# A change to a kernel

A Trainium2 kernel in raw Bass. Each change is traced through the code before it is run; then its result is given, and at the end why.

## The inputs

From the reference program:

~~~python
kernel_name = 'mk_xattn_ffn_d1_seqx_r8_2cee23'
~~~

The reference program's inputs, by name, type and shape:

~~~text
x: float32 [128, 64, 128]
ctx_1024: float32 [128, 64, 128]
mask_BxS2_bk0: bool [128, 64]
L0_xattn_Wq: float32 [128, 128]
L0_xattn_bq: float32 [128]
L0_xattn_Wk: float32 [128, 128]
L0_xattn_bk: float32 [128]
L0_xattn_Wv: float32 [128, 128]
L0_xattn_bv: float32 [128]
L0_xattn_Wo: float32 [128, 128]
L0_xattn_bo: float32 [128]
L0_ffn_wg1: float32 [128, 32]
L0_ffn_bg1: float32 [32]
L0_ffn_wg2: float32 [32, 8]
L0_ffn_w_in: float32 [8, 128, 256]
L0_ffn_w_out: float32 [8, 256, 128]
~~~

## The kernel

This version passes the check below. Parts that the changes do not touch are left out, as marked.

~~~python
import math
from contextlib import ExitStack
import numpy as np
import concourse.bass as bass
from concourse import mybir
F32 = mybir.dt.float32
F16 = mybir.dt.float16
U8 = mybir.dt.uint8
U32 = mybir.dt.uint32
ALU = mybir.AluOpType
ACT = mybir.ActivationFunctionType
AX = mybir.AxisListType.X
P = 128
B, L, D = 128, 64, 128
H = 16
DH = D // H
HH = H // 2
E, HID, G = 8, 256, 32
N = B * L
NT = N // P
U = 4
NS = NT // U
# ... lines 23 to 27 left out
VB = 32
J = H // 2
KTOP = 2
PAIRS = [(a, b) for a in range(E) for b in range(a + 1, E)]
NP = len(PAIRS)
BLK = P
REG = N + BLK
NB = (N + NP * (BLK - 1)) // BLK
EARLY = 13
NA = 24
assert NB <= P and NA * BLK <= EARLY * U * P - NP * (BLK - 1)
# ... lines 39 to 42 left out
X1, GATE, TOK = D, 2 * D, 2 * D + E
RW = 2 * D + E + 1
ROUND = float(3 << 22)
CH = 9
CNT = 4
RING = 5
RR = 4
RR_X = 6
GB = 4
GROUPS = [(p, b, min(GB, PART_OF[p] + NBS[p] - b)) for p in range(2) for b in range(PART_OF[p], PART_OF[p] + NBS[p], GB)]
PADS_BEFORE = (4, 5)
# ... lines 54 to 60 stand in the diff
    half = D // 2
    periods = np.float32(1.0) / np.float32(10000.0) ** (np.arange(half, dtype=np.float32) / np.float32(half))
    angles = np.arange(L, dtype=np.float32)[:, None] * periods[None, :].astype(np.float32)
    return np.stack([np.sin(angles), np.cos(angles)], axis=-1).reshape(L, D).astype(np.float32)
def build(nc, x, ctxT, mask, wqT, bq, wkT, bk, wvT, bv, woT, bo, wg1, bg1, wg2, w_in, w_out, out):
    pe_c = nc.inline_tensor(np.ascontiguousarray(position_encodings().T), name="pe_t")
    ident_c = nc.inline_tensor(np.eye(P, dtype=np.float32), name="ident")
    q_of_row = np.arange(P) % L
    causal_c = nc.inline_tensor(
        np.where(np.arange(L)[None, :] > q_of_row[:, None], -NEG_A, 0.0).astype(np.float32), name="causal")
    spread_c = nc.inline_tensor((NEG_B * np.eye(P)).astype(np.float16), name="mask_spread")
    ones_cols = np.zeros((P, 2, VB), np.float32)
    for j in range(2):
        for p in range(2):
            o = (2 * j + p) * DH
            ones_cols[p * L:(p + 1) * L, j, o:o + DH] = 1.0
    ones_cols = ones_cols.reshape(P, 2 * VB)
    ones_c = nc.inline_tensor(ones_cols, name="value_ones")
    tri_c = nc.inline_tensor((np.arange(P)[:, None] < np.arange(P)[None, :]).astype(np.float16), name="before")
    first_of, second_of = (np.array([q[i] for q in PAIRS], np.float32) for i in range(2))
# ... lines 81 to 88 stand in the diff
        "row": row_no,
        "token": tile_no * P + row_no,
    }
    fields = {k: np.broadcast_to(np.asarray(v, np.float32), (P, np.shape(v)[-1])) for k, v in fields.items()}
    ends = np.cumsum([v.shape[1] for v in fields.values()])
    place = {k: slice(int(e) - v.shape[1], int(e)) for (k, v), e in zip(fields.items(), ends)}
    NR = int(ends[-1])
    routing_c = nc.inline_tensor(np.ascontiguousarray(np.concatenate(list(fields.values()), axis=1)), name="routing")
    region_c = nc.inline_tensor(np.ascontiguousarray(fields["first"][:, 0:NP]), name="region_starts")
    next_c = nc.inline_tensor(np.ascontiguousarray(fields["to_next"]), name="expert_steps")
    padding = np.zeros((BLK, RW), np.float32)
    padding[:, TOK] = N + np.arange(BLK)
# ... lines 101 to 103 left out
    with ExitStack() as ctx:
        def sb(name, shape, dt=F32):
            return ctx.enter_context(nc.sbuf_tensor(name, shape, dt))
        def sem(name):
            return ctx.enter_context(nc.semaphore(name))
        bank = [ctx.enter_context(nc.psum_tensor(f"bank{i}", [P, 512], F32)) for i in range(4)]
# ... lines 110 to 115 left out
        bq_scaled = sb("bq_scaled", [P, 1])
        bv_s, bo_s = sb("bv_s", [P, 1]), sb("bo_s", [P, D])
        bvb_s, cvec = sb("bvb_s", [P, P]), sb("cvec", [P, D])
        pe_s, ident = sb("pe_s", [P, L]), sb("ident_s", [P, P])
        causal = sb("causal_s", [P, L])
        ones_s = sb("ones_s", [P, 2 * VB])
# ... lines 122 to 129 stand in the diff
        ctx_k = sb("ctx_k", [P, U * P])
        negmask = sb("negmask", [P, 2, 2 * U, L], F16)
        spread_s = sb("spread_s", [P, P], F16)
        stat1, mv1, rstd1 = sb("stat1", [P, U, 6]), sb("mv1", [P, U, 2]), sb("rstd1", [P, U])
        xn = sb("xn", [P, U, D])
        minus_half, eps_s = sb("minus_half", [P, U]), sb("eps_s", [P, U])
# ... lines 136 to 146 left out
        onT = sb("onT", [P, 2, P])
        stat2, mv2 = sb("stat2", [P, U, 6]), sb("mv2", [P, U, 2])
        var2, rstd2, shift2 = sb("var2", [P, U]), sb("rstd2", [P, U]), sb("shift2", [P, U])
        rows = sb("rows", [P, RR, U, RW])
        xt2 = sb("xt2", [P, U * P])
        hid_s = sb("hid_s", [P, P])
# ... lines 153 to 170 stand in the diff
        (s_zero, s_stat, s_xn, s_cp, s_neg, s_xt, s_xTs, s_k, s_kev, s_q, s_qev, s_v, s_vev, s_kz,
         s_sc, s_bqs, s_max, s_sub, s_exp, s_pt, s_ptev, s_pv, s_rden, s_norm, s_y, s_xres, s_res, s_bvb, s_cv, s_cvec, s_r1, s_st1, s_cv_ps, s_va1, s_mh) = (sem(n) for n in (
             "zeroed", "ln1_stats", "xn_ready", "ctx_k_ready", "negmask_ready", "xT_in_psum", "xT_ready",
             "k_in_psum", "k2_ready", "q_in_psum", "q2_ready", "v_in_psum", "vx_ready", "kx_zeroed",
             "scores_in_psum", "bq_scaled", "row_max", "scores_shifted", "probs_ready", "pt_in_psum",
             "pt_ready", "pv_in_psum", "rden_ready", "o_normed", "y_in_psum", "x_res_ready", "x1_ready",
             "bv_spread", "cvec_in_psum", "cvec_ready", "ln1_rstd", "ln1_bn", "bias_in_psum",
             "ln1_var_eps", "minus_half_set"))
        s_kx = [sem(f"keys_spread{i}") for i in range(2)]
        KXD = 16 * 2 * HH
        s_wg2z = sem("wg2_zeroed")
        s_w2, s_w3 = sem("attention_constants_in"), sem("routing_constants_in")
# ... lines 183 to 192 left out
        expert_oh = sb("expert_oh", [P, NB, 2, E])
        wi_all, wo = sb("wi_all", [P, E, HID]), sb("wo", [P, E, 2, D])
# ... lines 195 to 198 left out
        gtmp, gate = sb("gtmp", [P, 2, E]), sb("gate", [P, RH, 2])
# ... lines 200 to 202 left out
        s_tab, s_of, s_used, s_spread, s_tabp, s_tabd, s_wo, s_cum, s_tails, s_pad = (sem(n) for n in (
            "table_chain", "bins_found", "first_part_taken", "table_spread", "table_in_psum", "tables_ready", "expert_weights_in", "cum_zeroed",
            "tails_ready", "padding_stored"))
        s_xb = [sem(f"rows_loaded{i}") for i in range(RX)]
        s_wi = sem("w_in_copied")
        s_ysc = [sem(f"out_rows_scattered{i}") for i in range(RY)]
        s_tok, s_part = (sem(n) for n in ("token_rows_ready", "first_expert_added"))
        (s_bt, s_bte, s_up, s_gl, s_dn, s_gm, s_gt, s_yb) = (sem(n) for n in (
            "block_transposed", "xbT_ready", "up_in_psum", "gelu_ready", "down_in_psum", "gate_masked", "gate_picked",
            "yb_ready"))
        TBK, UBK, DBK, TABLE = [SA, SB], [PTA, PTB], [XB, W0], [W0, W1]
        def runs(s, lo=0, hi=NS - 1):
            return not isinstance(s, int) or lo <= s <= hi
        with nc.Block() as block:
            @block.sync
            def _(sp):
                def load_ctx(s):
                    sp.dma_start(ctx_in[:, s % RING, :], ctxT[:, s * (U * P):(s + 1) * (U * P)]).then_inc(s_cx[s % RING], 16)
                def load_x(s):
                    if s >= RR_X:
                        sp.wait_ge(s_res, U * (s - RR_X + 1))
# ... lines 224 to 247 left out
                for dst, src in ((wg1_s[:, :], wg1), (tri_s[:, :], tri_c.ap()), (run_s[:, :], region_c.ap()),
                                 (routing[:, :], routing_c.ap()),
# ... lines 250 to 275 left out
                def pad_regions(bins):
                    for first in range(bins.start, bins.stop, NP // 4):
                        _, values = nc.values_load_multi_w_load_instructions(
                            tails[0:1, first:first + NP // 4], engines=[mybir.EngineType.SP], min_val=0, max_val=ROWS - BLK,
                            skip_runtime_bounds_check_because="made on the chip by counting into existing regions")
                        for k in range(NP // 4):
                            start = (first + k) * REG
                            at = nc.s_assert_within(values[k], start, start + N,
                                                    skip_runtime_bounds_check_because="a region holds all tokens")
                            sp.dma_start(rows_d[bass.ds(at, BLK), :].rearrange("(a r) w -> a (r w)", a=16),
                                         pad_c.ap().rearrange("(a r) w -> a (r w)", a=16)).then_inc(s_pad, 16)
                def load_group(g):
                    p, first, n = GROUPS[g]
                    if first == PART_OF[p]:
                        sp.wait_ge(s_tabd, 3 * p + 1)
                    _, values = nc.values_load_multi_w_load_instructions(
                        row_table[0:1, first:first + n], engines=[mybir.EngineType.SP], min_val=0, max_val=ROWS - BLK,
                        skip_runtime_bounds_check_because="made on the chip from block numbers of existing regions")
                    if first == PART_OF[p]:
                        if p:
                            sp.wait_ge(s_pad, 16 * (NP + 1))
                        for i in range(RR):
                            sp.wait_ge(s_scat[i], 16 * U * len(range(i, NS if p else EARLY, RR)))
                    for k in range(n):
                        b = first + k
# ... lines 301 to 304 left out
                for g in range(len(GROUPS)):
                    if g in PADS_BEFORE:
                        if g == PADS_BEFORE[0]:
                            sp.wait_ge(s_tails, 1)
                        half = PADS_BEFORE.index(g)
# ... lines 310 to 314 left out
            def _(pe):
                def t_x(s):
                    pe.wait_ge(s_xn, s + 1)
                    for u in range(U):
                        last = nc.tensor.transpose(W0[:, u * P:(u + 1) * P], xn[:, u, :], ident[:, :])
                    last.then_inc(s_xt, 1)
# ... lines 321 to 326 left out
                def project_v(s):
                    pe.wait_ge(s_cx[s % RING], 16 * (s // RING + 1))
                    pe.wait_ge(s_qev, s + 1)
                    for u in range(U):
                        last = nc.tensor.matmul(W0[:, u * P:(u + 1) * P], ctx_in[:, s % RING, u * P:(u + 1) * P], wv_s[:, :],
                                                start=True, stop=True)
                    last.then_inc(s_v, 1)
                def scores(t, u, par, i=0, first=False):
                    if u == 0:
                        pe.wait_ge(s_kx[par], KXD * (i + 1))
                    if not first:
# ... lines 338 to 345 left out
                    for half in range(2):
                        r = slice(half * 64, half * 64 + 64)
                        for b in range(2):
                            last = nc.tensor.matmul(S_bank[half][b * L:(b + 1) * L, :].rearrange("p (h k) -> p h k", k=L),
                                                    spread_s[r, r], negmask[r, par, 2 * u + b, :].unsqueeze(1).broadcast_to([L, HH, L]),
                                                    start=False, stop=True)
                    last.then_inc(s_sc, 1)
                def transpose_probs(t, u):
                    pr = sm[:, u % 2, :, :].rearrange("p h k -> p (h k)")
                    for j in range(J):
                        if j == 0:
                            pe.wait_ge(s_exp, t + 1)
                        last = nc.tensor.transpose(PT_bank[j // 4][:, (j % 4) * P:(j % 4 + 1) * P],
                                                   pr[:, j * P:(j + 1) * P], ident[:, :])
                    last.then_inc(s_pt, 1)
                def values(t, u):
# ... lines 362 to 372 left out
                    for j in range(2):
                        for g in range(J // 2):
                            last = nc.tensor.matmul(XB[g * VB:(g + 1) * VB, P:2 * P],
                                                    ones_s[:, j * VB:(j + 1) * VB], pt[:, 2 * g + j, :],
                                                    start=False, stop=(j == 1), skip_group_check=True)
                    last.then_inc(s_pv, 1)
                def project_o(t):
                    if t:
                        pe.wait_ge(s_res, t)
                    pe.wait_ge(s_norm, t + 1)
                    nc.tensor.matmul(YB[:, 0:P], onT[:, t % 2, :], wo_s[:, :], start=True, stop=True).then_inc(s_y, 1)
# ... lines 384 to 399 left out
                def transpose_rows(r):
                    pe.wait_ge(s_xn2, r + 1)
                    for u in range(U):
                        last = nc.tensor.transpose(W1[:, u * P:(u + 1) * P], rows[:, r % RR, u, 0:D], ident[:, :])
                    last.then_inc(s_rt, 1)
                def gate_hidden(r):
                    pe.wait_ge(s_rte, r + 1)
                    for u in range(U):
                        last = nc.tensor.matmul(W1[u * G:(u + 1) * G, 0:P], wg1_s[:, :], xt2[:, u * P:(u + 1) * P],
                                                start=True, stop=True)
                    last.then_inc(s_rg, 1)
                def gate_logits(r):
                    pe.wait_ge(s_rge, r + 1)
                    nc.tensor.matmul(YB[:, 256:256 + U * E], hid_s[:, :], wg2_s[:, :, :].rearrange("p u e -> p (u e)"),
                                     start=True, stop=True).then_inc(s_rl, 1)
                def rank_tokens(r):
                    pe.wait_ge(s_sel, r + 1)
                    o, n = 288, 288 + U * NP
                    nc.tensor.matmul(YB[:, o:n], tri_s[:, :], sel16[:, :, :].rearrange("p u e -> p (u e)"),
                                     start=True, stop=False, skip_group_check=True)
                    for k in range(1, U):
                        nc.tensor.matmul(YB[:, o + k * NP:n], ones16[:, :],
                                         sel16[:, 0:U - k, :].rearrange("p u e -> p (u e)"),
                                         start=False, stop=False, skip_group_check=True)
                    for u in range(U):
                        last = nc.tensor.matmul(YB[:, n:n + NP], ones16[:, :], sel16[:, u, :],
                                                start=False, stop=(u == U - 1), skip_group_check=True)
                    last.then_inc(s_rank, 1)
                def turn_table(p):
                    pe.wait_ge(s_spread, p + 1)
                    for k in range(3):
                        last = nc.tensor.transpose(TABLE[p][:, k * P:(k + 1) * P], spread_out[:, k, :], ident[:, :])
                    last.then_inc(s_tabp, 1)
                def body(s, i, par):
                    for u in range(U):
# ... lines 435 to 450 left out
                                pe.wait_ge(s_neg, s + 2)
                            scores(t + 2, (u + 2) % U, par if u < 2 else 1 - par, i if u < 2 else i + par)
                        if u == 0 and runs(s, 2):
                            if runs(s, 0, NS - 2):
                                pe.wait_ge(s_kev, s + 2)
# ... lines 456 to 462 stand in the diff
                        values(t, u)
                        if before:
                            if u > 1 or runs(s, 1):
                                pe.wait_ge(s_res, t - 1)
# ... lines 467 to 489 stand in the diff
                        transpose_rows(NS - 1)
                        pe.wait_ge(s_lsh, NS - 1)
                        rank_tokens(NS - 2)
                    if b == 5:
                        gate_hidden(NS - 1)
                    if b == 7:
                        pe.wait_ge(s_pch, CNT * (NS - 2) + 2)
                        gate_logits(NS - 1)
                    if b == 10:
                        pe.wait_ge(s_lsh, NS)
                        rank_tokens(NS - 1)
                    if b == 13:
                        turn_table(1)
                def experts_of(g):
                    p, first, n = GROUPS[g]
                    if first == PART_OF[p]:
                        pe.wait_ge(s_tabd, 3 * p + 2)
                    _, values = nc.values_load_multi_w_load_instructions(
                        expert_table[0:1, first:first + n, :].rearrange("p b c -> p (b c)"),
                        engines=[mybir.EngineType.PE], min_val=0, max_val=E - 1,
                        skip_runtime_bounds_check_because="made on the chip, zero and one for blocks that hold no rows")
# ... lines 511 to 516 left out
                def up(b):
# ... lines 518 to 521 left out
                    for j in range(2):
                        for c in range(2):
                            last = nc.tensor.matmul(UBK[b % 2][:, (2 * j + c) * BLK:(2 * j + c + 1) * BLK],
                                                    wi[:, b % RH, j, c * P:(c + 1) * P], xbT[:, b % RH, :],
                                                    start=True, stop=True)
                    last.then_inc(s_up, 1)
                def down(b, experts):
# ... lines 529 to 531 left out
                    for j in range(2):
                        for c in range(2):
                            last = nc.tensor.matmul(DBK[b % 2][:, j * D:(j + 1) * D], hb[:, b % RH, 2 * j + c, :],
                                                    wo[:, bass.ds(experts[j], 1), c, :].rearrange("p e d -> p (e d)"),
                                                    start=(c == 0), stop=(c == 1))
                    last.then_inc(s_dn, 1)
                pe.wait_ge(s_wo, 32)
                pe.wait_ge(s_tabd, 3)
                for g, (p, first, n) in enumerate(GROUPS):
                    experts = experts_of(g)
                    if g == 0:
                        pe.wait_ge(s_sub, NT)
# ... lines 544 to 546 left out
                    for b in range(first, first + n):
# ... lines 548 to 551 left out
                        down(b, experts[2 * (b - first):2 * (b - first) + 2])
                        last_gates(b)
            @block.scalar
            def _(act):
# ... lines 556 to 562 left out
                def v_evac(s):
# ... lines 564 to 567 left out
                    for b in range(2):
                        for p in range(2):
                            o = b * VB + p * DH
                            last = nc.scalar.activation(vx[p * 64:p * 64 + 64, s % 2, :, :, o:o + DH],
                                                        src[b * 64:b * 64 + 64, :, :, p, :], ACT.Copy)
                    last.then_inc(s_vev, 1)
# ... lines 574 to 583 left out
                def ln1_norm(s):
                    act.wait_ge(s_r1, s + 1)
                    for u in range(U):
                        last = nc.scalar.activation(xn[:, u, :], x_in[:, s % RR_X, u, :], ACT.Identity,
                                                    bias=shift1[:, u:u + 1], scale=rstd1[:, u:u + 1])
                    last.then_inc(s_xn, 1)
                def ln2_norm(r):
                    act.wait_ge(s_r2, r + 1)
                    for u in range(U):
                        last = nc.scalar.activation(rows[:, r % RR, u, 0:D], rows[:, r % RR, u, X1:X1 + D], ACT.Identity,
                                                    bias=shift2[:, u:u + 1], scale=rstd2[:, u:u + 1])
                    last = nc.scalar.activation(rows[:, r % RR, :, TOK], token_rows[:, r * U:(r + 1) * U], ACT.Copy)
                    last.then_inc(s_xn2, 1)
# ... lines 597 to 665 left out
                def experts_of(g):
                    p, first, n = GROUPS[g]
                    if first == PART_OF[p]:
                        act.wait_ge(s_tabd, 3 * p + 2)
                    _, values = nc.values_load_multi_w_load_instructions(
                        expert_table[0:1, first:first + n, :].rearrange("p b c -> p (b c)"),
                        engines=[mybir.EngineType.Activation], min_val=0, max_val=E - 1,
                        skip_runtime_bounds_check_because="made on the chip, zero and one for blocks that hold no rows")
                    return values
                def copy_w_in(b, experts):
                    if b >= RH:
                        act.wait_ge(s_up, b - RH + 1)
                    for j in range(2):
                        nc.scalar.copy(wi[:, b % RH, j, :],
                                       wi_all[:, bass.ds(experts[j], 1), :].rearrange("p e h -> p (e h)")
                                       ).then_inc(s_wi, 1)
                act.wait_ge(s_wo, 32)
                for g, (p, first, n) in enumerate(GROUPS):
                    experts = experts_of(g)
                    for b in range(first, first + n):
# ... lines 686 to 688 left out
                        copy_w_in(b, experts[2 * (b - first):2 * (b - first) + 2])
# ... lines 690 to 692 left out
            def _(dve):
                def ln1_stats(s):
                    dve.wait_ge(s_x[s % RING], 16 * (s // RING + 1))
                    for u in range(U):
                        last = nc.vector.bn_stats(stat1[:, u, :], x_in[:, s % RR_X, u, :])
                    last.then_inc(s_st1, 1)
                def ln1_variance():
                    for u in range(U):
                        last = nc.vector.bn_aggr(mv1[:, u, :], stat1[:, u, :])
                    last.then_inc(s_stat, 1)
                def x_evac(s):
                    dve.wait_ge(s_xt, s + 1)
                    nc.vector.tensor_tensor(xT[:, :].rearrange("p (b k) -> p b k", k=L),
                                            W0[:, :].rearrange("p (b k) -> p b k", k=L),
                                            pe_s[:, :].unsqueeze(1).broadcast_to([P, 2 * U, L]), ALU.add
                                            ).then_inc(s_xTs, 1)
                def make_mask(s, par):
                    dve.wait_ge(s_m[s % RING], 16 * (s // RING + 1))
                    nc.vector.scalar_tensor_tensor(out=negmask[:, par, :, :], in0=mask_in[:, s % RING, :, :], scalar=-NEG_A,
                                                   in1=causal[:, :].unsqueeze(1).broadcast_to([P, 2 * U, L]),
                                                   op0=ALU.mult, op1=ALU.min).then_inc(s_neg, 1)
                def row_maxima(t):
                    dve.wait_ge(s_sc, t + 1)
                    nc.vector.reduce_max(smax[:, :], S2[:, :].rearrange("p (h k) -> p h k", k=L), AX).then_inc(s_max, 1)
                def subtract_maxima(t, u):
                    dve.wait_ge(s_max, t + 1)
                    nc.vector.tensor_tensor(sm[:, u % 2, :, :], S2[:, :].rearrange("p (h k) -> p h k", k=L),
                                            smax[:, :].unsqueeze(2).broadcast_to([P, H, L]), ALU.subtract
                                            ).then_inc(s_sub, 1)
                def normalise(t):
                    if t > 1:
                        dve.wait_ge(s_y, t - 1)
# ... lines 725 to 727 left out
                    nc.vector.tensor_tensor(onT[:, t % 2, :], XB[:, 0:P], rden[:, :], ALU.mult).then_inc(s_norm, 1)
                def residual(t):
                    dve.wait_ge(s_y, t + 1)
                    dve.wait_ge(s_xres, t // U + 1)
                    s, u = t // U, t % U
                    if u == 0 and runs(s, RR):
                        dve.wait_ge(s_scat[s % RR], 16 * U * (s // RR))
                    nc.vector.tensor_tensor(rows[:, s % RR, u, X1:X1 + D], YB[:, 0:P], x_in[:, s % RR_X, u, :], ALU.add
                                            ).then_inc(s_res, 1)
                def ln2_stats(r):
                    dve.wait_ge(s_res, 4 * r + 4)
                    for u in range(U):
                        last = nc.vector.bn_stats(stat2[:, u, :], rows[:, r % RR, u, X1:X1 + D])
                    last.then_inc(s_st2, 1)
                def ln2_variance():
                    for u in range(U):
                        last = nc.vector.bn_aggr(mv2[:, u, :], stat2[:, u, :])
                    last.then_inc(s_mv2, 1)
                def wide(v):
                    return v[:, :].unsqueeze(2).broadcast_to([P, U, E])
                def take_logits(r):
                    logits = YB[:, 256:256 + U * E].rearrange("p (u e) -> p u e", e=E)
                    dve.wait_ge(s_rl, r + 1)
                    nc.vector.reduce_max(r_max[:, :], logits, AX).then_inc(s_ch, 1)
                    dve.wait_ge(s_ch, r * CH + 1)
                    if r:
                        dve.wait_ge(s_rex, r)
                    nc.vector.tensor_tensor(lg[:, :, :], logits, wide(r_max), ALU.subtract).then_inc(s_lsh, 1)
                def gate_probs(r):
                    def link(n, ins):
                        ins.then_inc(s_ch, 1)
                        dve.wait_ge(s_ch, r * CH + n)
# ... lines 760 to 765 stand in the diff
                        nc.vector.max(largest[:, u, :], probs[:, u, :]).then_inc(s_ch, 1)
                    dve.wait_ge(s_ch, r * CH + 8)
                    nc.vector.tensor_copy(two_largest[:, :, 0:KTOP], largest[:, :, 0:KTOP]).then_inc(s_ch, 1)
                def select(r):
                    for u in range(U):
# ... lines 771 to 790 stand in the diff
                    nc.vector.tensor_tensor(rank[:, :, :], YB[:, 288:288 + U * NP].rearrange("p (u e) -> p u e", e=NP),
                                            run.unsqueeze(1).broadcast_to([P, U, NP]), ALU.add
                                            ).then_inc(s_pch, 1)
                    dve.wait_ge(s_pch, CNT * r + 1)
                    nc.vector.tensor_tensor(run, YB[:, 288 + U * NP:288 + (U + 1) * NP], run, ALU.add
                                            ).then_inc(s_pch, 1)
                def positions(r):
                    dve.wait_ge(s_pch, CNT * r + 2)
                    nc.vector.tensor_tensor(rank[:, :, :], rank[:, :, :], sel16[:, :, :], ALU.mult).then_inc(s_pch, 1)
                    dve.wait_ge(s_pch, CNT * r + 3)
                    nc.vector.reduce_sum(pos_f[:, :], rank[:, :, :], AX).then_inc(s_pch, 1)
                    dve.wait_ge(s_pch, CNT * r + 4)
                    nc.vector.tensor_copy(pos[:, r % RR, :], pos_f[:, :]).then_inc(s_pos, 1)
                LINKS = 13
                def blocks_of_bins(p):
                    done = LINKS * p
                    nc.vector.tensor_tensor(count[:, :], run_s[:, :], first_row[:, 0:NP], ALU.subtract).then_inc(s_tab, 1)
                    nc.vector.tensor_tensor(apart[:, :], first_row[:, 1:NP + 1], first_row[:, 0:NP], ALU.subtract
                                            ).then_inc(s_tab, 1)
                    dve.wait_ge(s_tab, done + 1)
                    nc.vector.tensor_scalar(blocks_f[:, 0, :], count[:, :], 1.0 / BLK, (BLK - 1) / (2.0 * BLK) * (1 if p else -1),
                                            ALU.mult, ALU.add).then_inc(s_tab, 1)
# ... lines 813 to 818 left out
                    nc.vector.scalar_tensor_tensor(out=to_next[:, 0, :], in0=cum[:, 0, LEAD:LEAD + NP], scalar=-float(BLK),
                                                   in1=apart[:, :], op0=ALU.mult, op1=ALU.add).then_inc(s_tab, 1)
# ... lines 821 to 828 left out
                def bins_of_blocks(p):
                    done = LINKS * p
                    nc.vector.tensor_tensor(past[:, :], ends, row_no.broadcast_to([P, NP]), ALU.is_le).then_inc(s_tab, 1)
                    dve.wait_ge(s_tab, done + 12)
                    nc.vector.tensor_tensor(moved[:, :, :], to_next[:, :, :],
                                            past[:, :].unsqueeze(1).broadcast_to([P, 3, NP]), ALU.mult).then_inc(s_tab, 1)
                    dve.wait_ge(s_tab, done + 13)
                    nc.vector.reduce_sum(of_block[:, :], moved[:, :, :], AX).then_inc(s_of, 1)
                    dve.wait_ge(s_of, p + 1)
                    nc.vector.tensor_tensor(spread_out[:, :, :], of_block[:, :].unsqueeze(2).broadcast_to([P, 3, P]),
                                            base.unsqueeze(2).broadcast_to([P, 3, P]), ALU.add
                                            ).then_inc(s_spread, 1)
                def write_tables(p):
                    n, mine = NBS[p], slice(PART_OF[p], PART_OF[p] + NBS[p])
                    experts = TABLE[p][:, P:3 * P].rearrange("p (c b) -> p b c", c=2)[:, 0:n, :]
                    dve.wait_ge(s_tabp, p + 1)
                    nc.vector.tensor_scalar(row_table[:, mine], TABLE[p][:, 0:n], first_row[:, 0:1], float(IDLE_AT),
                                            ALU.add, ALU.min).then_inc(s_tabd, 1)
                    nc.vector.tensor_copy(expert_table[:, mine, :], experts).then_inc(s_tabd, 1)
                    nc.vector.tensor_tensor(expert_oh[:, mine, :, :], experts.unsqueeze(3).broadcast_to([P, n, 2, E]),
                                            experts_s.unsqueeze(1).unsqueeze(1).broadcast_to([P, n, 2, E]), ALU.is_equal
                                            ).then_inc(s_tabd, 1)
                def start_second_part():
                    nc.vector.tensor_scalar(taken[:, :], cum[:, len(SHIFTS) % 2, LEAD - 1:LEAD + NP], float(NA), None, ALU.min
                                            ).then_inc(s_used, 1)
                    dve.wait_ge(s_used, 1)
                    nc.vector.tensor_tensor(used[:, :], taken[:, 1:NP + 1], taken[:, 0:NP], ALU.subtract).then_inc(s_used, 1)
                    dve.wait_ge(s_used, 2)
                    dve.wait_ge(s_tabd, 1)
                    nc.vector.scalar_tensor_tensor(out=first_row[:, 0:NP], in0=used[:, :], scalar=float(BLK),
                                                   in1=first_row[:, 0:NP], op0=ALU.mult, op1=ALU.add).then_inc(s_used, 1)
                    dve.wait_ge(s_used, 3)
# ... lines 861 to 864 left out
                nc.vector.memset(two_largest[:, :, :], -2.0).then_inc(s_two, 1)
# ... lines 866 to 870 left out
                nc.vector.tensor_scalar(bq_scaled[:, :], bq_s[:, :], SCALE, None, ALU.mult).then_inc(s_bqs, 1)
# ... lines 872 to 878 left out
                nc.vector.tensor_copy(bvb_s[:, :], bv_s[:, 0:1].broadcast_to([P, P])).then_inc(s_bvb, 1)
                nc.vector.memset(vx[:, :, :, :, :], 0.0).then_inc(s_zero, 1)
                dve.wait_ge(s_two, 1)
# ... lines 882 to 886 left out
                def body(s, i, par):
                    for u in range(U):
                        t = s * U + u
                        before = u or runs(s, 1)
                        after = u < U - 1 or runs(s, 0, NS - 2)
                        ahead = runs(s, 0, NS - 3)
                        if after:
                            if u or runs(s, 1):
# ... lines 895 to 917 stand in the diff
                            ln1_variance()
                        if u == 2 and runs(s, 1):
                            dve.wait_ge(s_st2, s)
                            if runs(s, 2):
                                dve.wait_ge(s_r2, s - 1)
                            ln2_variance()
                        if before:
                            normalise(t - 1)
                        if u > 1 or runs(s, 1):
                            if u == 2 and runs(s, 2):
                                dve.wait_ge(s_xn2, s - 1)
                            residual(t - 2)
# ... lines 930 to 940 left out
                        if u == 2 and runs(s, 2):
                            gate_probs(s - 2)
                        if u == 3 and runs(s, 2):
                            select(s - 2)
                for s in range(NS):
# ... lines 946 to 951 stand in the diff
                ln2_stats(NS - 1)
# ... lines 953 to 958 stand in the diff
                    find_two_largest(r)
                    dve.wait_ge(s_ch, r * CH + 9)
                    select(r)
                def last_gates(b):
                    if b == 0:
# ... lines 964 to 969 left out
                    if b == 10:
                        count_tokens(NS - 1)
                        dve.wait_ge(s_pch, CNT * (NS - 1) + 2)
# ... lines 973 to 979 left out
                    if b == 14:
                        write_tables(1)
# ... lines 982 to 986 left out
                def pick_gates(b):
                    dve.wait_ge(s_xb[b % RX], 16 * (b // RX + 1))
                    if b in PART_OF:
                        dve.wait_ge(s_tabd, 3 * PART_OF.index(b) + 3)
# ... lines 991 to 996 left out
                    nc.vector.tensor_tensor(gtmp[:, :, :],
                                            xb[:, b % RX, GATE:GATE + E].unsqueeze(1).broadcast_to([P, 2, E]),
                                            expert_oh[:, b, :, :], ALU.mult).then_inc(s_gm, 1)
                    nc.vector.tensor_copy(token_row[:, b % RY:b % RY + 1], xb[:, b % RX, TOK:TOK + 1]).then_inc(s_tok, 1)
                    dve.wait_ge(s_gm, b + 1)
                    nc.vector.reduce_sum(gate[:, b % RH, :], gtmp[:, :, :], AX).then_inc(s_gt, 1)
                def gated(b):
                    dve.wait_ge(s_gt, b + 1)
                    dve.wait_ge(s_dn, b + 1)
                    nc.vector.scalar_tensor_tensor(out=part[:, b % 2, :], in0=DBK[b % 2][:, 0:D], scalar=gate[:, b % RH, 0:1],
                                                   in1=xb[:, b % RX, X1:X1 + D], op0=ALU.mult, op1=ALU.add
                                                   ).then_inc(s_part, 1)
                    dve.wait_ge(s_part, b + 1)
                    nc.vector.scalar_tensor_tensor(out=yb[:, b % RY, :], in0=DBK[b % 2][:, D:2 * D],
                                                   scalar=gate[:, b % RH, 1:2], in1=part[:, b % 2, :],
                                                   op0=ALU.mult, op1=ALU.add).then_inc(s_yb, 1)
# ... lines 1013 to 1021 left out
            def _(pool):
                def add_positions(s):
# ... lines 1024 to 1026 left out
                    nc.gpsimd.tensor_tensor(ctx_k[:, :].rearrange("p (b k) -> p b k", k=L),
                                            ctx_in[:, s % RING, :].rearrange("p (b k) -> p b k", k=L), pe_s[:, :].unsqueeze(1).broadcast_to([P, 2 * U, L]),
                                            ALU.add).then_inc(s_cp, 1)
                def rstd_1(s):
# ... lines 1031 to 1034 left out
                    nc.gpsimd.tensor_tensor(shift1[:, :], mv1[:, :, 0], minus_one[:, :], ALU.mult).then_inc(s_va1, 1)
# ... lines 1036 to 1038 left out
                    nc.gpsimd.tensor_tensor(shift1[:, :], shift1[:, :], rstd1[:, :], ALU.mult).then_inc(s_r1, 1)
                def residual_bias(s):
                    pool.wait_ge(s_xn, s + 1)
                    v = x_in[:, s % RR_X, :, :]
                    nc.gpsimd.tensor_tensor(v, v, cvec[:, :].unsqueeze(1).broadcast_to([P, U, D]), ALU.add
# ... lines 1044 to 1059 left out
                def rstd_2(r):
                    pool.wait_ge(s_mv2, r + 1)
                    if runs(r, 1):
                        pool.wait_ge(s_xn2, r)
                    nc.gpsimd.tensor_tensor(var2[:, :], mv2[:, :, 1], eps_s[:, :], ALU.add).then_inc(s_va2, 1)
                    nc.gpsimd.tensor_tensor(shift2[:, :], mv2[:, :, 0], minus_one[:, :], ALU.mult).then_inc(s_va2, 1)
                    pool.wait_ge(s_va2, 3 * r + 2)
# ... lines 1067 to 1072 stand in the diff
                    pool.wait_ge(s_pos, r + 1)
                def scatter_rows(r, tiles):
                    for u in tiles:
                        nc.gpsimd.indirect_dma_start(
                            out=rows_d, out_offset=bass.IndirectOffsetOnAxis(ap=pos[:, r % RR, u:u + 1], axis=0),
# ... lines 1078 to 1092 stand in the diff
                                residual_bias(s + 1)
# ... lines 1094 to 1100 stand in the diff
                            else:
                                pool.wait_ge(s_norm, s * U + 2)
                            add_positions(s + 3)
                        if u == 3 and runs(s, 3, NS - 2):
                            scatter_rows(s - 3, (3,))
                for s in range(NS):
                    body(s, s // 2, s % 2)
                def scatter_out(b):
                    pool.wait_ge(s_tok, b + 1)
                    pool.wait_ge(s_yb, b + 1)
                    nc.gpsimd.indirect_dma_start(
# ... lines 1112 to 1122 stand in the diff
                        scatter_rows(r, range(U))
                    scatter_out(b)
def kernel(x, ctx_1024, mask_BxS2_bk0, L0_xattn_Wq, L0_xattn_bq, L0_xattn_Wk, L0_xattn_bk, L0_xattn_Wv, L0_xattn_bv,
           L0_xattn_Wo, L0_xattn_bo, L0_ffn_wg1, L0_ffn_bg1, L0_ffn_wg2, L0_ffn_w_in, L0_ffn_w_out):
    import concourse.bacc as bacc
    from concourse.bass_utils import run_bass_kernel_spmd
    def laid(a, *shape):
        a = np.asarray(a)
        return np.ascontiguousarray(a.reshape(shape) if shape else a)
    def turned(a):
        return np.ascontiguousarray(np.asarray(a).T)
# ... lines 1134 to 1150 left out
~~~

## The check

Each version is built for the chip and then run in the instruction-level simulator with its race detector on. The run must end, and the outputs must be finite and agree with the reference within bounds. A version can fail by a data race, a semaphore race, a deadlock, NaN or inf, wrong values, a read of memory that it has not written, or a refusal by the build. The simulator fills memory that was never written with NaN and refuses most reads of bytes that still belong to an earlier tile.

## Change 1, to the kernel above

~~~diff
--- before.py
+++ after.py
@@ -54,7 +54,8 @@
 RX = 10
 RH = 3
 RY = 10
-SCATTER_AT = (4, 12)
+PAIR_AT = (1, 8)
+SCATTER_AT = (4, 11)
 SHIFTS = (1, 2, 4, 8, 16)
 LEAD = SHIFTS[-1]
 def position_encodings():
@@ -81,8 +82,6 @@
     tile_no, row_no = np.arange(NT)[None, :], np.arange(P)[:, None]
     fields = {
         "experts": np.arange(E),
-        "bits": 2 ** np.arange(E),
-        "codes": 2 ** first_of + 2 ** second_of,
         "to_next": np.concatenate([np.diff(first_of, append=0.0), np.diff(second_of, append=1.0)]),
         "base": np.stack([BLK * np.arange(P), np.zeros(P), np.ones(P)], axis=1),
         "first": np.arange(NP + 1) * REG,
@@ -122,8 +121,8 @@
         wg1_s, bg1_s, wg2_s = sb("wg1_s", [D, G]), sb("bg1_s", [P, 1]), sb("wg2_s", [P, U, E])
         tri_s, ones16 = sb("tri_s", [P, P], F16), sb("ones16", [P, P], F16)
         run_s, routing = sb("run_s", [P, NP]), sb("routing_s", [P, NR])
-        experts_s, bits, codes, base, row_no, token_rows, first_row = (
-            routing[:, place[k]] for k in ("experts", "bits", "codes", "base", "row", "token", "first"))
+        experts_s, base, row_no, token_rows, first_row = (
+            routing[:, place[k]] for k in ("experts", "base", "row", "token", "first"))
         x_in = sb("x_in", [P, RR_X, U, D])
         ctx_in = sb("ctx_in", [P, RING, U * P])
         mask_in = sb("mask_in", [P, RING, 2 * U, L], U8)
@@ -153,18 +152,18 @@
         lg, ex, probs, left = (sb(n, [P, U, E]) for n in ("lg", "ex", "probs", "left"))
         largest, two_largest = sb("largest", [P, U, 8]), sb("two_largest", [P, U, 8])
         r_max, r_sum, r_inv = (sb(n, [P, U]) for n in ("r_max", "r_sum", "r_inv"))
-        chosen, coded, code = sb("chosen", [P, U, E]), sb("coded", [P, U, E]), sb("code", [P, U])
+        chosen = sb("chosen", [P, U, E])
         sel16 = sb("sel16", [P, U, NP], F16)
         rank = sb("rank", [P, U, NP])
         pos_f = sb("pos_f", [P, U])
         pos = sb("pos", [P, RR, U], U32)
         (s_st2, s_mv2, s_va2, s_r2, s_xn2, s_rt, s_rte, s_rg, s_rge, s_rl, s_lsh, s_rex, s_ch, s_sel, s_rank,
-         s_pos, s_gate, s_pch, s_left, s_two, s_chosen, s_coded, s_code) = (sem(n) for n in (
+         s_pos, s_gate, s_pch, s_left, s_two, s_chosen) = (sem(n) for n in (
              "ln2_bn", "ln2_stats", "ln2_var_eps", "ln2_rstd", "rows_normed", "xn2_transposed", "xt2_ready",
              "hidden_in_psum", "hidden_ready", "logits_in_psum", "logits_shifted", "logits_exp",
              "routing_chain", "selection_ready", "rank_in_psum", "positions_ready",
              "gates_written", "positions_chain", "two_largest_replaced", "two_largest_filled",
-             "experts_chosen", "pair_coded", "pair_code_ready"))
+             "experts_chosen"))
         s_scat = [sem(f"rows_scattered{i}") for i in range(RR)]
         s_w = sem("weights_in")
         s_x, s_cx, s_m = ([sem(f"{n}{i}") for i in range(RING)] for n in ("x_loaded", "ctx_loaded", "mask_loaded"))
@@ -456,7 +455,7 @@
                             transpose_rows(s - 2)
                         if u == 3 and runs(s, 0, NS - 2):
                             project_v(s + 1)
-                        if u == 2 and s == NS - 1:
+                        if u == 3 and s == NS - 1:
                             turn_table(0)
                         if u == 0:
                             pe.wait_ge(s_vev, s + 1)
@@ -467,23 +466,25 @@
                             if u == 2 and runs(s, 2):
                                 pe.wait_ge(s_lsh, s - 1)
                             if u == 0 and runs(s, 3):
+                                rank_tokens(s - 3)
+                            if u == 1 and runs(s, 3):
                                 pe.wait_ge(s_pch, CNT * (s - 3) + 2)
                             if u == 1 and runs(s, 2):
                                 gate_logits(s - 2)
-                            if u == 3 and runs(s, 2):
-                                rank_tokens(s - 2)
                             project_o(t - 1)
                         if u == 0 and runs(s, 2):
                             gate_hidden(s - 2)
                 for s in range(NS):
                     body(s, s // 2, s % 2)
-                pe.wait_ge(s_pch, CNT * (NS - 3) + 2)
+                pe.wait_ge(s_res, NT - 1)
+                rank_tokens(NS - 3)
                 project_o(NT - 1)
                 transpose_rows(NS - 2)
                 gate_hidden(NS - 2)
                 def last_gates(b):
                     if b == 0:
                         pe.wait_ge(s_res, NT)
+                        pe.wait_ge(s_pch, CNT * (NS - 3) + 2)
                         gate_logits(NS - 2)
                     if b == 3:
                         pe.wait_ge(s_rge, NS - 1)
@@ -760,6 +761,8 @@
                     dve.wait_ge(s_rex, r + 1)
                     link(2, nc.vector.reduce_sum(r_sum[:, :], ex[:, :, :], AX))
                     link(3, nc.vector.reciprocal(r_inv[:, :], r_sum[:, :]))
+                    if r:
+                        dve.wait_ge(s_gate, r)
                     link(4, nc.vector.tensor_tensor(probs[:, :, :], ex[:, :, :], wide(r_inv), ALU.mult))
                 def find_two_largest(r):
                     for u in range(U):
@@ -771,20 +774,11 @@
                         last = nc.vector.match_replace(left[:, u, :], two_largest[:, u, :], probs[:, u, :], -1.0)
                     last.then_inc(s_left, 1)
                     dve.wait_ge(s_left, r + 1)
+                    if r:
+                        dve.wait_ge(s_sel, r)
                     nc.vector.tensor_tensor(chosen[:, :, :], left[:, :, :], probs[:, :, :], ALU.not_equal
                                             ).then_inc(s_chosen, 1)
                     dve.wait_ge(s_chosen, r + 1)
-                    nc.vector.tensor_tensor(coded[:, :, :], chosen[:, :, :], bits.unsqueeze(1).broadcast_to([P, U, E]),
-                                            ALU.mult).then_inc(s_coded, 1)
-                    nc.vector.tensor_tensor(rows[:, r % RR, :, GATE:GATE + E], chosen[:, :, :], probs[:, :, :], ALU.mult
-                                            ).then_inc(s_gate, 1)
-                    dve.wait_ge(s_coded, r + 1)
-                    nc.vector.reduce_sum(code[:, :], coded[:, :, :], AX).then_inc(s_code, 1)
-                    dve.wait_ge(s_code, r + 1)
-                    nc.vector.tensor_tensor(sel16[:, :, :], code[:, :].unsqueeze(2).broadcast_to([P, U, NP]),
-                                            codes.unsqueeze(1).broadcast_to([P, U, NP]), ALU.is_equal
-                                            ).then_inc(s_sel, 1)
-                    dve.wait_ge(s_sel, r + 1)
                 def count_tokens(r):
                     dve.wait_ge(s_rank, r + 1)
                     run = run_s[:, :]
@@ -895,23 +889,19 @@
                                 dve.wait_ge(s_pt, t)
                             row_maxima(t + 1)
                             subtract_maxima(t + 1, (u + 1) % U)
-                        if u == 0 and runs(s, 3):
+                        if u == 1 and runs(s, 3):
                             dve.wait_ge(s_y, t - 1)
                             count_tokens(s - 3)
-                        if u == 2 and runs(s, 2):
-                            dve.wait_ge(s_y, t - 1)
-                            take_logits(s - 2)
-                        if u == 0 and runs(s, 3):
                             positions(s - 3)
                             if s == EARLY + 2:
                                 dve.wait_ge(s_cum, 1)
                                 blocks_of_bins(0)
-                        if u == 1 and s == EARLY + 2:
+                        if u == 2 and runs(s, 2):
+                            dve.wait_ge(s_y, t - 1)
+                            take_logits(s - 2)
+                        if u == 2 and s == EARLY + 2:
                             ends_of_bins(0)
                             bins_of_blocks(0)
-                        if u == 3 and s == EARLY + 2:
-                            write_tables(0)
-                            start_second_part()
                         if u == 1 and ahead:
                             dve.wait_ge(s_st1, s + 3)
                             dve.wait_ge(s_r1, s + 2)
@@ -946,6 +936,7 @@
                     body(s, s // 2, s % 2)
                 normalise(NT - 1)
                 residual(NT - 2)
+                dve.wait_ge(s_y, NT - 1)
                 count_tokens(NS - 3)
                 positions(NS - 3)
                 residual(NT - 1)
@@ -953,6 +944,8 @@
                 dve.wait_ge(s_st2, NS)
                 dve.wait_ge(s_r2, NS - 1)
                 ln2_variance()
+                write_tables(0)
+                start_second_part()
                 def choose(r):
                     take_logits(r)
                     gate_probs(r)
@@ -1067,6 +1060,20 @@
                     nc.gpsimd.tensor_tensor(rstd2[:, :], var2[:, :], minus_half[:, :], ALU.pow).then_inc(s_va2, 1)
                     pool.wait_ge(s_va2, 3 * r + 3)
                     nc.gpsimd.tensor_tensor(shift2[:, :], shift2[:, :], rstd2[:, :], ALU.mult).then_inc(s_r2, 1)
+                def pair_of(r):
+                    pool.wait_ge(s_chosen, r + 1)
+                    if r:
+                        pool.wait_ge(s_rank, r)
+                        pool.wait_ge(s_pch, CNT * (r - 1) + 3)
+                    at = 0
+                    for a in range(E - 1):
+                        n = E - 1 - a
+                        last = nc.gpsimd.tensor_tensor(sel16[:, :, at:at + n], chosen[:, :, a + 1:E],
+                                                       chosen[:, :, a:a + 1].broadcast_to([P, U, n]), ALU.mult)
+                        at += n
+                    last.then_inc(s_sel, 1)
+                    nc.gpsimd.tensor_tensor(rows[:, r % RR, :, GATE:GATE + E], chosen[:, :, :], probs[:, :, :], ALU.mult
+                                            ).then_inc(s_gate, 1)
                 def rows_complete(r):
                     pool.wait_ge(s_gate, r + 1)
                     pool.wait_ge(s_xn2, r + 1)
@@ -1078,15 +1085,14 @@
                             in_=rows[:, r % RR, u, :], in_offset=None).then_inc(s_scat[r % RR], 16)
                 def body(s, i, par):
                     for u in range(U):
-                        if u == 0:
-                            if runs(s, 3):
-                                rows_complete(s - 3)
-                                scatter_rows(s - 3, (0,))
+                        if u == 0 and runs(s, 3):
+                            pair_of(s - 3)
                         if u == 1:
                             if runs(s, 0, NS - 3):
                                 rstd_1(s + 2)
                             if runs(s, 3):
-                                scatter_rows(s - 3, (1,) if s < NS - 1 else (1, 2))
+                                rows_complete(s - 3)
+                                scatter_rows(s - 3, (0,) if s < NS - 1 else (0, 1))
                         if u == 2:
                             if runs(s, 0, NS - 2):
                                 pool.wait_ge(s_norm, s * U + 1)
@@ -1094,7 +1100,7 @@
                             if runs(s, 1):
                                 rstd_2(s - 1)
                             if runs(s, 3):
-                                scatter_rows(s - 3, (2,) if s < NS - 1 else (3,))
+                                scatter_rows(s - 3, (1, 2) if s < NS - 1 else (2, 3))
                         if u == 3 and runs(s, 0, NS - 4):
                             if runs(s, 2):
                                 pool.wait_ge(s_ch, (s - 2) * CH + 4)
@@ -1112,11 +1118,14 @@
                         out=out, out_offset=bass.IndirectOffsetOnAxis(ap=token_row[:, b % RY:b % RY + 1], axis=0),
                         in_=yb[:, b % RY, :], in_offset=None, bounds_check=N - 1, oob_is_err=False
                         ).then_inc(s_ysc[b % RY], 16)
+                pair_of(NS - 3)
                 rows_complete(NS - 3)
-                scatter_rows(NS - 3, (0, 1))
+                scatter_rows(NS - 3, (0,))
                 rstd_2(NS - 1)
-                scatter_rows(NS - 3, (2, 3))
+                scatter_rows(NS - 3, (1, 2, 3))
                 for b in range(NB):
+                    if b in PAIR_AT:
+                        pair_of(NS - 2 + PAIR_AT.index(b))
                     if b in SCATTER_AT:
                         r = NS - 2 + SCATTER_AT.index(b)
                         rows_complete(r)
~~~

### Trace

1. Hunks in order.
- Constants: `PAIR_AT = (1, 8)` is new, and `SCATTER_AT` goes from (4, 12) to (4, 11).
- `bits` and `codes` leave the routing table. `coded`, `code` and their semaphores go.
- PE: `turn_table(0)` (W0) moves from u 2 to u 3 of the last body. `rank_tokens(s - 3)` (bank YB, columns 288 to 428) now runs at u 0, and the `s_pch` wait moves to u 1.
- PE tail: the `s_pch` wait before `project_o(NT - 1)` is replaced by `s_res` and `rank_tokens(NS - 3)`; the `s_pch` wait returns at b 0.
- DVE: `probs` waits on `s_gate`, `chosen` waits on `s_sel`, and the coding block is removed. `count_tokens` and `positions` move to u 1; the table work moves later.
- DVE tail: `dve.wait_ge(s_y, NT - 1)` is added before `count_tokens(NS - 3)`.
- Pool: `pair_of` writes `sel16` and the gate columns of `rows`; scatters shift later.

2. Does `pair_of` write all of `sel16`? With E = 8 the widths are 7, 6, 5, 4, 3, 2, 1, total 28 = NP, in the order of `PAIRS`. The product of two 0/1 values equals the old code comparison when exactly two experts are chosen. All operands are SBUF, so Pool is allowed to access them. One `then_inc` on the last instruction covers the earlier ones: the Trainium skill's GPSIMD page says completion needs all eight cores, and each core takes its instructions in turn. Coverage is full.

3. Can `sel16` be overwritten early? `pair_of(r)` waits `s_rank >= r` (PE reads of r-1 finished) and `s_pch >= 4(r-1)+3` (the DVE multiply of r-1 finished). For r = 1 these are 1 and 3; for r = 13 they are 13 and 51. PE waits `s_sel >= r+1`, and DVE's read follows `s_rank >= r+1`. These close it.

4. Are `chosen` and `probs` protected from DVE's next round? `probs` of r waits `s_gate >= r`, after Pool's last read of both. `chosen` additionally waits `s_sel >= r`. Since `gate_probs(r)` precedes `select(r)` on DVE, the gate multiply of r-1 has also finished reading `chosen`. Closed.

5. Are the gate columns of a reused `rows` slot safe? In body s, DVE's `residual` at u 2 waits `s_scat[s % RR]` before filling the slot, and `s_chosen` for that group comes later. Pool's write is therefore after the old scatter. `rows_complete` waits `s_gate`, `s_xn2` and `s_pos`, so the new scatter is ordered.

6. Does the new Pool link make a cycle? Body 3: Pool u 0 needs `s_chosen >= 1`, given by `select(0)` in DVE body 2, u 3. PE u 0 then ranks group 0, DVE u 1 counts it, and Pool u 1 waits for `s_pos >= 1`. DVE u 2's `gate_probs(1)` needs `s_gate >= 1`, already issued at Pool u 0. Body 15 repeats this with group 12. No cycle appears.

7. Is bank YB exclusive in the loop? Take s = 8. PE at t = 32 waits `s_res >= 31`, ranks group 5, then runs `project_o(31)`, which takes `s_y` to 32. DVE at t = 33 waits `s_y >= 32` before `count_tokens(5)`. PE's next YB write, at t = 33, waits `s_res >= 32` and `s_pch >= 22`. The count is fenced on both sides. `take_logits(6)` at t = 34 waits `s_y >= 33`, after both `gate_logits(6)` and `project_o(32)`; PE's next write waits `s_lsh >= 7`. Closed in the loop.

8. Does `turn_table(0)` hang or collide on W0? DVE issues `bins_of_blocks(0)` at s 15, u 2; PE waits for it at u 3. DVE's preceding `take_logits(13)` needs only PE's u 1 work. `project_v(16)` does not exist. `write_tables(0)` reads W0, and PE waits `s_tabd >= 3` before the expert blocks reuse W0. That wait closes it.

9. The tail must repeat step 7's fence. PE runs `pe.wait_ge(s_res, NT - 1)` (63), `rank_tokens(13)`, then `project_o(63)`. That function waits `s_res >= 63`, already true, and `s_norm >= 64`, given by `normalise(63)`, which DVE issues before `residual(62)`. There is no `s_pch` wait before its write of `YB[:, 0:P]`.

10. What holds DVE back meanwhile? `residual(62)` itself waits `s_y >= 63`, so the added `dve.wait_ge(s_y, NT - 1)` is also 63 and adds nothing. Value 63 is reached by `project_o(62)` in the last body; `project_o(63)` produces 64. `count_tokens(13)` then waits on PE only through `s_rank >= 14`, raised by `rank_tokens(13)` before `project_o(63)` begins. Only `residual(63)` waits `s_y >= 64`, and it follows the count. Thus DVE reads YB 288:428 while PE may write YB 0:128, all 128 partitions, one bank.

11. Would disjoint columns save it? The Trainium skill's PSUM page says a TensorE write and a VectorE read of one bank and quadrant collide even at disjoint columns, and the chip does not arbitrate. The removed `pe.wait_ge(s_pch, CNT * (NS - 3) + 2)` was the fence; its copy at b 0 comes after the write. So the pair is unordered, and both sides are released by the same matmul's completion.

12. Remaining tail: `pair_of(14)` at b 1 precedes the printed `rank_tokens(14)` before b 5, and `pair_of(15)` at b 8 precedes the rank at b 10. Some DVE lines there are left out; the printed order shows no cycle.

13. Forecast: a PSUM bank conflict on YB between `project_o(63)` and `count_tokens(13)`. The missing order exists on every schedule, and the overlap is close because both follow `rank_tokens(13)`. Values would likely be right otherwise, since the columns are disjoint, and no hang was found to come before it.

Verdict before the run: it fails with a data race (chance of passing: 7 in 100).

### Result

The version failed with a data race.

~~~text
PsumBankConflict: PSUM bank conflict (core 0): DVE READ(bank3) and the earlier PE WRITE(bank3) both use PSUM bank 3, partitions 0-31, and nothing orders them: the earlier instruction is PE instruction #3026 and engine DVE is only synchronized with PE instructions through #3025.
Prior Instruction I-5219 :  PE Matmult wait:S[o_normed]>=64 out=[dt.float32@bank3_set:[[512, 128], [1, 128]]] in=[dt.float32@wo_s_set:[[128, 128], [1, 128]], dt.float32@onT_set+128:[[256, 128], [1, 128]]] start_tensor_calc=True stop_tensor_calc=True tile_size=(128, 128) tile_position=(0, 0)  update:S[y_in_psum]++1
Current Instruction I-13928 : DVE TensorTensor wait:S[rank_in_psum]>=14 out=[dt.float32@rank_set:[[112, 128], [1, 112]]] in=[dt.float32@bank3_set+288:[[512, 128], [1, 112]], dt.float32@run_s_set:[[28, 128], [0, 4], [1, 28]]] op=AluOpType.add  update:S[positions_chain]++1
~~~

## Trying a fix

Step 10 found it: PE #3026, waiting `o_normed` >= 64, is `project_o(63)` writing bank3; the DVE read, waiting `rank_in_psum` >= 14, is `count_tokens(13)`. The added `s_y` wait is one short. DVE must await 64, which keeps the new PE order.

~~~diff
--- before.py
+++ after.py
@@ -937,5 +937,5 @@
                 normalise(NT - 1)
                 residual(NT - 2)
-                dve.wait_ge(s_y, NT - 1)
+                dve.wait_ge(s_y, NT)
                 count_tokens(NS - 3)
                 positions(NS - 3)
~~~

Waiting for 64 puts both bank reads of `count_tokens(13)` after `project_o(63)`. PE's next YB write, at b 0, already waits `s_pch` >= 54. No cycle arises: `normalise(63)` and `residual(62)` precede the new wait, and `pair_of(13)` needs only earlier DVE work. The remaining risk is a fault among the moved table work or the left-out expert-loop lines, which the first message could have hidden. Chance of passing: 86 in 100.

The patched version passed the check.

The run confirms the cure in the simulator; the patched version was not run on a chip. It puts the count behind the projection and leaves PE's order as the change set it. By the printed code, an `s_pch` wait for 54 between `rank_tokens(NS - 3)` and `project_o(NT - 1)` would also do, but it takes back part of the change and was not run. The forecast's "needs only earlier DVE work" is false: `pair_of(13)` also runs `pool.wait_ge(s_rank, r)`, which PE raises for group 12. No cycle follows.

## Why change 1 failed

The deciding rule comes from the message and the Trainium skill's PSUM page: two engines must not use one bank and quadrant together, disjoint columns included. Before the change, PE's `s_pch` wait ahead of `project_o(NT - 1)` kept the projection behind both reads of the count. The page records an error status and wrong reads, so a chip would be exposed whenever the two overlap; not run there.

The trace in hindsight. The forecast was right. Steps 9 and 10 decided it. Step 11 is false in "both sides are released by the same matmul's completion". DVE's count is released by `s_rank`, but the projection's semaphore wait is `s_norm`, raised by `normalise(NT - 1)`; PE merely issues it after the rank matmuls. The finding does not depend on that phrase. Step 8 is too narrow in "needs only PE's u 1 work": `take_logits(13)` also runs `dve.wait_ge(s_rex, r)`, a wait for 13. No hang came of it in the passing run. Step 12 rests partly on left-out DVE lines. The passing run supports, in the simulator, the closings in steps 2 to 8, since `pair_of`, its waits and the moved table work stand unchanged in the patched version.

To carry over. When a software-pipelined step moves relative to another writer of its PSUM bank and quadrant, redo the epilogue separately: check that each matmul into them is either counted by the reader's wait or itself waits for the read. A wait for an earlier count may already be implied and fence nothing.
